# A change to a kernel

A Trainium2 kernel in Tile. Each change is traced through the code before it is run; then its result is given, and at the end why.

## The kernel

This version passes the check below.

~~~python
import math
from contextlib import ExitStack
import numpy as np
import concourse.bass as bass
import concourse.tile as tile
from concourse import mybir
from concourse._compat import with_exitstack
F32 = mybir.dt.float32
F16 = mybir.dt.float16
AF = mybir.ActivationFunctionType
ALU = mybir.AluOpType
AX = mybir.AxisListType
PSUM = bass.MemoryType.PSUM
DRAM = bass.MemoryType.DRAM
H, D, C = 20, 8, 160
S, T, CE = 128, 77, 256
NIP, TT = 4, 73
NG, GH = 7, 3
GW = GH * T
SCALE = 1.0 / math.sqrt(D)
MROW = 96
KST = MROW + H
G = 4
NSTR = 2
OFFSET = 24
ACT_K = ()
NQ = G * S
TOK = G * T
SHUF = [24 + r // D if r < 24 else (r if r < 27 else 24) for r in range(32)]
def nheads(g):
    return min(GH, H - GH * g)
def tile_off(g, i):
    return 0 if i == 0 else nheads(g) * T - 128
def host_consts():
    kmask = np.zeros((72, GH), np.float32)
    for r in range(72):
        kmask[r, (r % 24) // D] = 1.0
    kind = np.zeros((H, NG, GW), np.float16)
    for h in range(H):
        g, j = divmod(h, GH)
        kind[h, g, j * T:(j + 1) * T] = -1.0
    vmask = np.zeros((128, 2, 2, 24), np.float32)
    vinit = np.zeros((128, NG, 2, 32), np.float32)
    for ty, g in ((0, 0), (1, NG - 1)):
        for i in range(2):
            for p in range(128):
                col = tile_off(g, i) + p
                if i == 1 and col < 128:
                    continue
                j = col // T
                vmask[p, ty, i, j * D:(j + 1) * D] = 1.0
    for g in range(NG):
        ty = 1 if g == NG - 1 else 0
        for i in range(2):
            for j in range(GH):
                jj = j if j < nheads(g) else 0
                vinit[:, g, i, 24 + j] = vmask[:, ty, i, jj * D]
    mv1 = np.zeros((128, H, 86), np.float16)
    mv1[:TT, :, 85] = 1.0
    vipm = np.zeros((80, H), np.float32)
    for n in range(NIP):
        for h in range(H):
            vipm[n * H + h, h] = 1.0
    ident = np.eye(128, dtype=np.float32)
    return {"c_kmask": kmask, "c_kind": kind, "c_vmask": vmask.reshape(128, -1), "c_vinit": vinit.reshape(128, -1),
            "c_mv1": mv1.reshape(128, -1), "c_vipm": vipm, "c_ident": ident, "c_ident16": ident.astype(np.float16)}
@with_exitstack
def xattn_kernel(ctx: ExitStack, tc: tile.TileContext, a: dict, out: bass.AP, layers=(0, 1, 2, 3)):
    nc = tc.nc
    x, ctx_t = a["x"], a["ctx_2048"]
    B = x.shape[0]
    NGRP = B // G
    NBT = min(B, 32)
    NA = B // NBT
    pools = {}
    def pool(name, bufs=1, space=None):
        kw = {"space": space} if space is not None else {}
        return ctx.enter_context(tc.tile_pool(name=name, bufs=bufs, **kw))
    cst = pool("cst")
    dram = pool("dram", 1, DRAM)
    psum = pool("psum", 2, PSUM)
    pvp = pool("pvp", 1, PSUM)
    ring = pool("ring")
    pro = ctx.enter_context(ExitStack())
    w = pro.enter_context(tc.tile_pool(name="wpro", bufs=2))
    def ps(tag, shape, dt=F32, bufs=2):
        return psum.tile(shape, dt, name="ps_" + tag, tag=tag, bufs=bufs)
    def ct(name, shape, dt=F32):
        return cst.tile(shape, dt, name=name, tag=name)
    ident = ct("ident", [128, 128])
    ident16 = ct("ident16", [128, 128], F16)
    kmask = ct("kmask", [72, GH])
    nc.sync.dma_start(kmask, a["c_kmask"])
    vmask = ct("vmask", [128, 2, 2, 24])
    vipm = ct("vipm", [80, H])
    fmask = ct("fmask", [S, 1])
    nc.sync.dma_start(ident, a["c_ident"])
    nc.sync.dma_start(ident16, a["c_ident16"])
    nc.sync.dma_start(vmask.rearrange("p a b c -> p (a b c)"), a["c_vmask"])
    nc.sync.dma_start(vipm, a["c_vipm"])
    nc.sync.dma_start(fmask, a["fside_S_0"].rearrange("(s o) -> s o", o=1))
    one16 = ct("one16", [128, 16, 1])
    nc.vector.memset(one16, 1.0)
    nc.scalar.preload_act_table_set("natural_log_exp_and_others")
    kblks, vblks, qss, pvs = [], [], [], []
    for i in range(NSTR):
        kb = ring.tile([128, G, NG, GW], F16, name=f"kb{i}", tag=f"kb{i}")
        for b in range(G):
            (nc.gpsimd if b % 2 else nc.vector).memset(kb[:, b], 0.0)
            nc.sync.dma_start(kb[MROW:KST, b], a["c_kind"])
        kblks.append(kb)
        vb = ring.tile([128, G, NG, 2, 32], F32, name=f"vb{i}", tag=f"vb{i}")
        for b in range(G):
            nc.sync.dma_start(vb[:, b].rearrange("p a b c -> p (a b c)"), a["c_vinit"])
        vblks.append(vb)
        q_ = ring.tile([128, NG, NQ], F16, name=f"qs{i}", tag=f"qs{i}")
        nc.gpsimd.memset(q_, 0.0)
        qss.append(q_)
    for i in range(2):
        p_ = pvp.tile([128, 2, 2, S], F32, name=f"pv{i}", tag=f"pv{i}")
        nc.vector.memset(p_, 1.0)
        pvs.append(p_)
    NP3 = 1
    phis, plos, mvs = [], [], []
    for i in range(NP3):
        ph = ring.tile([128, H, S], F16, name=f"ph{i}", tag=f"ph{i}")
        pl = ring.tile([128, H, S], F16, name=f"pl{i}", tag=f"pl{i}")
        nc.gpsimd.memset(ph, 0.0)
        nc.gpsimd.memset(pl, 0.0)
        phis.append(ph)
        plos.append(pl)
    for i in range(2):
        mh = ring.tile([128, H, 86], F16, name=f"mh{i}", tag=f"mh{i}")
        ml = ring.tile([128, H, 86], F16, name=f"ml{i}", tag=f"ml{i}")
        nc.sync.dma_start(mh.rearrange("p a b -> p (a b)"), a["c_mv1"])
        nc.gpsimd.memset(ml, 0.0)
        mvs.append((mh, ml))
    def load_w(W, transposed):
        kin = W.shape[1] if transposed else W.shape[0]
        nch = (kin + 127) // 128
        dst = w.tile([128, 2, C], F32, name="wld", tag="wld")
        if not transposed:
            for c in range(nch):
                n = min(128, kin - c * 128)
                nc.sync.dma_start(dst[:n, c, :], W[c * 128:c * 128 + n, :])
            return dst
        src = w.tile([128, 2, CE], F32, name="wsrc", tag="wsrc", bufs=1)
        nc.sync.dma_start(src[:, 0, :kin], W[0:128, :])
        nc.sync.dma_start(src[:32, 1, :kin], W[128:160, :])
        for c in range(nch):
            n = min(128, kin - c * 128)
            p_ = ps("M", [128, C])
            nc.tensor.transpose(p_[:n, 0:128], src[:, 0, c * 128:c * 128 + n], ident)
            nc.tensor.transpose(p_[:n, 128:160], src[:32, 1, c * 128:c * 128 + n], ident[:32, :32])
            nc.vector.tensor_copy(dst[:n, c, :], p_[:n])
        return dst
    names = {
        0: ("L0_xattn_to_q_w", "L0_xattn_to_k_w", "L0_xattn_to_v_w", "L0_xattn_to_out_w", "L0_xattn_to_out_b", False),
        1: ("L1_xattn_Wq", "L1_xattn_Wk", "L1_xattn_Wv", "L1_xattn_Wout", "L1_xattn_bout", False),
        2: ("L2_xattn_Wq", "L2_xattn_Wk", "L2_xattn_Wv", "L2_xattn_Wo", "L2_xattn_bo", True),
        3: ("L3_xattn_W_q", "L3_xattn_W_k", "L3_xattn_W_v", "L3_xattn_W_out", "L3_xattn_b_out", False),
    }
    wqh = ct("wqh", [128, 4, NG, 32], F16)
    wql = ct("wql", [128, 4, NG, 32], F16)
    wqr = ct("wqr", [96, 4, NG, 32], F16)
    for t_ in (wqh, wql, wqr):
        nc.gpsimd.memset(t_, 0.0)
    wkh = ct("wkh", [128, 2, 4 * C], F16)
    wkl = ct("wkl", [128, 2, 4 * C], F16)
    wvh = ct("wvh", [128, 2, 4 * C], F16)
    wvl = ct("wvl", [128, 2, 4 * C], F16)
    wo = ct("wo", [128, 3, 2, C])
    nc.gpsimd.memset(wo, 0.0)
    w3 = ct("w3", [128, C])
    w3r = ct("w3r", [128, G, C])
    nc.gpsimd.memset(w3r, 0.0)
    bias3 = ct("bias3", [S, C])
    def padq(t_, l, rows):
        return t_[rows, l, 0:6, 0:24], t_[rows, l, 6, 0:16]
    def gsplit(ap):
        return ap[:, 0:144].rearrange("p (g r) -> p g r", r=24), ap[:, 144:160]
    for l in (3, 0, 1, 2):
        nq, nk, nv, no, nb, tr = names[l]
        dq = load_w(a[nq], tr)
        m0, m1 = gsplit(dq[:, 0, :])
        r0, r1 = gsplit(dq[:32, 1, :])
        for (hi, lo, src_) in ((padq(wqh, l, slice(0, 128)), padq(wql, l, slice(0, 128)), (m0, m1)),):
            for k_ in range(2):
                nc.scalar.copy(hi[k_], src_[k_])
                nc.vector.tensor_tensor(lo[k_], src_[k_], hi[k_], ALU.subtract)
        rh0, rh1 = padq(wqr, l, slice(0, 32)), padq(wqr, l, slice(32, 64))
        rl = padq(wqr, l, slice(64, 96))
        for k_, src_ in enumerate((r0, r1)):
            nc.scalar.copy(rh0[k_], src_)
            nc.scalar.copy(rh1[k_], src_)
            nc.vector.tensor_tensor(rl[k_], src_, rh0[k_], ALU.subtract)
        for nm, hi, lo in ((nk, wkh, wkl), (nv, wvh, wvl)):
            dk = load_w(a[nm], tr)
            sl = slice(l * C, (l + 1) * C)
            nc.scalar.copy(hi[:, :, sl], dk)
            nc.vector.tensor_tensor(lo[:, :, sl], dk, hi[:, :, sl], ALU.subtract)
        if l == 3:
            nc.sync.dma_start(w3, a[no][0:128, :])
            for q_ in range(4):
                nc.sync.dma_start(w3r[32 * q_:32 * q_ + 32, q_, :], a[no][128:160, :])
            nc.sync.dma_start(bias3, a[nb].rearrange("(o c) -> o c", o=1).to_broadcast([S, C]))
        elif not tr:
            for g in range(NG):
                n = nheads(g) * D
                nc.sync.dma_start(wo[32 * (g % 4):32 * (g % 4) + n, l, g // 4, :], a[no][24 * g:24 * g + n, :])
            nc.sync.dma_start(wo[24:25, l, 0, :], a[nb].rearrange("(o c) -> o c", o=1))
        else:
            src = w.tile([128, 2, CE], F32, name="wsrc", tag="wsrc", bufs=1)
            nc.sync.dma_start(src[:, 0, :C], a[no][0:128, :])
            nc.sync.dma_start(src[:32, 1, :C], a[no][128:160, :])
            for g in range(NG):
                n = nheads(g) * D
                p_ = ps("M", [128, C])
                nc.tensor.transpose(p_[:n, 0:128], src[:, 0, 24 * g:24 * g + n], ident)
                nc.tensor.transpose(p_[:n, 128:160], src[:32, 1, 24 * g:24 * g + n], ident[:32, :32])
                nc.vector.tensor_copy(wo[32 * (g % 4):32 * (g % 4) + n, l, g // 4, :], p_[:n])
            nc.sync.dma_start(wo[24:25, l, 0, :], a[nb].rearrange("(o c) -> o c", o=1))
    ipnT = [ct(f"ipnT{i}", [128, 2, NA, 128], F16) for i in range(2)]
    kipd = [dram.tile([C + 8, B, NIP], F16, name=f"kipd{i}", tag=f"kipd{i}") for i in range(2)]
    vipd = dram.tile([NA, NIP, NBT, C], F32, name="vipd", tag="vipd")
    ipT = [w.tile([128, 2, NA, 128], F16, name=f"ipT{i}", bufs=1) for i in range(2)]
    if 3 in layers:
        wkip = load_w(a["L3_xattn_W_k_ip"], False)
        wvip = load_w(a["L3_xattn_W_v_ip"], False)
        wkiph = w.tile([128, 2, C], F16, name="wkiph", bufs=1)
        wkipl = w.tile([128, 2, C], F16, name="wkipl", bufs=1)
        wviph = w.tile([128, 2, C], F16, name="wviph", bufs=1)
        wvipl = w.tile([128, 2, C], F16, name="wvipl", bufs=1)
        for s_, h_, l_ in ((wkip, wkiph, wkipl), (wvip, wviph, wvipl)):
            nc.scalar.copy(h_, s_)
            nc.vector.tensor_tensor(l_, s_, h_, ALU.subtract)
        NT = NIP * NBT
        for i in range(2):
            nc.gpsimd.memset(ipT[i], 0.0)
            nc.gpsimd.memset(ipnT[i], 0.0)
        for ai in range(NA):
            ip = w.tile([128, CE], F32, name="ip", bufs=1)
            for n in range(NIP):
                nc.sync.dma_start(ip[n * NBT:(n + 1) * NBT, :], ctx_t[ai * NBT:(ai + 1) * NBT, TT + n, :])
            sq = w.tile([128, CE], F32, name="ipsq", bufs=1)
            nc.vector.tensor_tensor(sq[:NT], ip[:NT], ip[:NT], ALU.mult)
            ss = w.tile([128, 1], F32, name="ipss", bufs=1)
            nc.vector.tensor_reduce(ss[:NT], sq[:NT], AX.X, ALU.add)
            nc.vector.tensor_scalar(ss[:NT], ss[:NT], 1e-30, None, ALU.max)
            nc.scalar.activation(ss[:NT], ss[:NT], AF.Ln)
            nc.scalar.activation(ss[:NT], ss[:NT], AF.Exp, scale=0.5)
            nc.vector.tensor_scalar(ss[:NT], ss[:NT], 1e-12, None, ALU.max)
            rr = w.tile([128, 1], F32, name="iprr", bufs=1)
            nc.vector.reciprocal(rr[:NT], ss[:NT])
            ipn = w.tile([128, CE], F32, name="ipn", bufs=1)
            nc.vector.tensor_scalar(ipn[:NT], ip[:NT], rr[:NT], None, ALU.mult)
            for src_, dst_ in ((ip, ipT), (ipn, ipnT)):
                h_ = w.tile([128, 2, CE], F16, name="iphl", bufs=1)
                nc.scalar.copy(h_[:NT, 0], src_[:NT])
                nc.vector.tensor_tensor(h_[:NT, 1], src_[:NT], h_[:NT, 0], ALU.subtract)
                for i in range(2):
                    p_ = ps("M", [128, 2, 128], F16)
                    for c in range(2):
                        nc.tensor.transpose(p_[:, c, :NT], h_[:NT, i, c * 128:(c + 1) * 128], ident16[:NT, :NT])
                    nc.vector.tensor_copy(dst_[i][:, :, ai, :NT], p_[:, :, :NT])
        for m0, mn in ((0, 128), (128, 32)):
            p_ = ps("M", [128, NA, 128])
            k_ = 0
            for c in range(2):
                for wt, xt in ((wkiph, ipT[0]), (wkipl, ipT[0]), (wkiph, ipT[1])):
                    nc.tensor.matmul(p_[:mn], wt[:, c, m0:m0 + mn], xt[:, c], start=(k_ == 0), stop=(k_ == 5))
                    k_ += 1
            kh = w.tile([128, NA, NBT, NIP], F16, name="kiph", bufs=1)
            kl = w.tile([128, NA, NBT, NIP], F16, name="kipl", bufs=1)
            for ai in range(NA):
                pv_ = p_[:mn, ai, :NT].rearrange("p (n b) -> p b n", b=NBT)
                nc.scalar.copy(kh[:mn, ai], pv_)
                nc.vector.tensor_tensor(kl[:mn, ai], pv_, kh[:mn, ai], ALU.subtract)
            for i, t_ in enumerate((kh, kl)):
                fl = t_.rearrange("p a b n -> p (a b n)")
                nc.sync.dma_start(kipd[i][m0:m0 + mn].rearrange("r b n -> r (b n)"), fl[:mn])
                if mn == 32:
                    nc.sync.dma_start(kipd[i][C:C + 8].rearrange("r b n -> r (b n)"), fl[0:8])
        for ai in range(NA):
            p_ = ps("M", [128, C])
            k_ = 0
            for c in range(2):
                for wt, xt in ((wviph, ipT[0]), (wvipl, ipT[0]), (wviph, ipT[1])):
                    nc.tensor.matmul(p_, xt[:, c, ai, :], wt[:, c, :], start=(k_ == 0), stop=(k_ == 5))
                    k_ += 1
            vv = w.tile([128, C], F32, name="vipsb", bufs=1)
            nc.vector.tensor_copy(vv[:NT], p_[:NT])
            nc.sync.dma_start(vipd[ai].rearrange("n b c -> (n b) c"), vv[:NT])
    pro.close()
    w = pool("w", 2)
    NDR = NSTR + 1
    kds = [[dram.tile([4 * C + 8, TOK], F16, name=f"kd{i}_{k}", tag=f"kd{i}_{k}") for k in range(2)] for i in range(NDR)]
    vds = [dram.tile([TOK, 4 * C], F32, name=f"vd{i}", tag=f"vd{i}") for i in range(NDR)]
    def do_kv(gi):
        kd, vd = kds[gi % NDR], vds[gi % NDR]
        b0 = gi * G
        cf = ctx_t[b0:b0 + G].rearrange("b t f -> (b t) f")
        cx = w.tile([128, 3, CE], F32, name="cx", bufs=1)
        nc.sync.dma_start(cx[:, 0:2, :], cf[0:256].rearrange("(k p) f -> p k f", p=128))
        nc.sync.dma_start(cx[:52, 2, :], cf[256:308])
        ch = w.tile([128, 2, 3, CE], F16, name="ch", bufs=1)
        cT = [w.tile([128, 2, TOK], F16, name=f"cT{i}", bufs=1) for i in range(2)]
        for (n, sl) in ((128, slice(0, 2)), (52, slice(2, 3))):
            nc.gpsimd.tensor_copy(ch[:n, 0, sl], cx[:n, sl])
            nc.gpsimd.tensor_tensor(ch[:n, 1, sl], cx[:n, sl], ch[:n, 0, sl], ALU.subtract)
        for i in range(2):
            p_ = ps("M", [128, 2, TOK], F16)
            for c in range(2):
                for k_, n in ((0, 128), (1, 128), (2, 52)):
                    nc.tensor.transpose(p_[:, c, k_ * 128:k_ * 128 + n], ch[:n, i, k_, c * 128:(c + 1) * 128], ident16[:n, :n])
            nc.vector.tensor_copy(cT[i], p_)
        for m in range(5):
            p_ = ps("M", [128, TOK])
            k_ = 0
            for c in range(2):
                for wt, xt in ((wkh, cT[0]), (wkl, cT[0]), (wkh, cT[1])):
                    nc.tensor.matmul(p_, wt[:, c, m * 128:(m + 1) * 128], xt[:, c], start=(k_ == 0), stop=(k_ == 5))
                    k_ += 1
            kh = w.tile([128, TOK], F16, name="kh")
            kl = w.tile([128, TOK], F16, name="kl")
            nc.scalar.copy(kh, p_)
            nc.vector.tensor_tensor(kl, p_, kh, ALU.subtract)
            nc.sync.dma_start(kd[0][m * 128:(m + 1) * 128, :], kh)
            nc.sync.dma_start(kd[1][m * 128:(m + 1) * 128, :], kl)
            if m == 4:
                nc.sync.dma_start(kd[0][640:648, :], kh[0:8])
                nc.sync.dma_start(kd[1][640:648, :], kl[0:8])
        for k_, n in ((0, 128), (1, 128), (2, 52)):
            vs = w.tile([128, 4 * C], F32, name="vs", bufs=1)
            for o0, on in ((0, 480), (480, 160)):
                p_ = ps("M", [128, 480])
                i = 0
                for c in range(2):
                    for wt, xt in ((wvh, cT[0]), (wvl, cT[0]), (wvh, cT[1])):
                        nc.tensor.matmul(p_[:n, :on], xt[:, c, k_ * 128:k_ * 128 + n], wt[:, c, o0:o0 + on], start=(i == 0), stop=(i == 5))
                        i += 1
                nc.scalar.copy(vs[:n, o0:o0 + on], p_[:n, :on])
            nc.sync.dma_start(vd[k_ * 128:k_ * 128 + n, :], vs[:n])
        gh = gl = None
        if 3 in layers:
            ai, bb = divmod(b0, NBT)
            p_ = ps("M", [TT, G, T])
            for b in range(G):
                for part in range(2):
                    k_ = 0
                    for c in range(2):
                        for i, j in ((0, 0), (0, 1), (1, 0)):
                            lh = cT[i][:, c, b * T:b * T + TT]
                            if part == 0:
                                nc.tensor.matmul(p_[:, b, 0:TT], lh, cT[j][:, c, b * T:b * T + TT], start=(k_ == 0), stop=(k_ == 5))
                            else:
                                rh = ipnT[j][:, c, ai, :NIP * NBT].rearrange("p (n b) -> p n b", b=NBT)[:, :, bb + b]
                                nc.tensor.matmul(p_[:, b, TT:T], lh, rh, start=(k_ == 0), stop=(k_ == 5))
                            k_ += 1
            gh = w.tile([TT, G, T], F16, name="gh", bufs=2)
            gl = w.tile([TT, G, T], F16, name="gl", bufs=2)
            nc.scalar.copy(gh, p_)
            nc.vector.tensor_tensor(gl, p_, gh, ALU.subtract)
        return gh, gl
    cnt = {"pv": 0, "p3": 0, "mv": 0}
    def nxt(name, lst):
        i = cnt[name]
        cnt[name] += 1
        return lst[i % len(lst)]
    def load_kblk(st, gi, l):
        kd, kb = kds[gi % NDR], kblks[st]
        nt = T if l < 3 else TT
        kc = w.tile([72, NG, TOK], F16, name="kc", bufs=1)
        for sl_, i in ((0, 0), (1, 1), (2, 0)):
            nc.sync.dma_start(kc[24 * sl_:24 * sl_ + 24], kd[i][l * C:l * C + 168, :].rearrange("(g r) t -> r g t", r=24))
        if l == 3:
            ki = w.tile([72, NG, G, NIP], F16, name="ki", bufs=1)
            for sl_, i in ((0, 0), (1, 1), (2, 0)):
                nc.sync.dma_start(ki[24 * sl_:24 * sl_ + 24], kipd[i].rearrange("(g r) b n -> r g b n", r=24)[:, :, gi * G:gi * G + G, :])
        kcv = kc.rearrange("p g (b t) -> p b g t", b=G)
        for j in range(GH):
            ng = NG if j < 2 else NG - 1
            dst, src_, m_ = kb[0:72, :, 0:ng, j * T:j * T + nt], kcv[:, :, 0:ng, 0:nt], kmask[0:72, j:j + 1]
            if j in ACT_K:
                nc.scalar.activation(dst, src_, AF.Copy, scale=m_)
            else:
                nc.vector.tensor_scalar(dst, src_, m_, None, ALU.mult)
            if l == 3:
                nc.vector.tensor_scalar(kb[0:72, :, 0:ng, j * T + TT:(j + 1) * T], ki[:, 0:ng].rearrange("p g b n -> p b g n"), m_, None, ALU.mult)
        return kb
    def load_vblk(st, gi, l):
        vd, vb = vds[gi % NDR], vblks[st]
        vdv = vd.rearrange("(b t) c -> t b c", b=G)[:, :, l * C:(l + 1) * C]
        for i in range(2):
            vf = w.tile([128, G, C], F32, name="vf", bufs=2)
            if i == 0:
                nc.sync.dma_start(vf[0:77], vdv[0:77])
                nc.sync.dma_start(vf[77:128], vdv[0:51])
            else:
                nc.sync.dma_start(vf[0:51], vdv[26:77])
                nc.sync.dma_start(vf[51:128], vdv[0:77])
            for b in range(G):
                nc.gpsimd.tensor_tensor(
                    vb[:, b, 0:6, i, 0:24], vf[:, b, 0:144].rearrange("p (g r) -> p g r", r=24),
                    vmask[:, 0:1, i, :].to_broadcast([128, 6, 24]), ALU.mult)
            nc.gpsimd.tensor_tensor(vb[:, :, 6, i, 0:16], vf[:, :, 144:160], vmask[:, 1:2, i, 0:16].to_broadcast([128, G, 16]), ALU.mult)
        return vb
    def do_q(st, xs, l):
        xhl = w.tile([128, G, 352], F16, name="xhl")
        xT = w.tile([128, 3, NQ], F16, name="xT")
        pA_ = ps("M", [128, 2, NQ], F16)
        pB_ = ps("M", [96, NQ], F16)
        for b2 in range(0, G, 2):
            bs = slice(b2, b2 + 2)
            nc.scalar.copy(xhl[:, bs, 0:128], xs[:, bs, 0:128])
            nc.scalar.copy(xhl[:, bs, 256:288], xs[:, bs, 128:160])
            nc.gpsimd.tensor_tensor(xhl[:, bs, 128:256], xs[:, bs, 0:128], xhl[:, bs, 0:128], ALU.subtract)
            nc.gpsimd.tensor_tensor(xhl[:, bs, 288:320], xs[:, bs, 128:160], xhl[:, bs, 256:288], ALU.subtract)
            nc.gpsimd.tensor_copy(xhl[:, bs, 320:352], xhl[:, bs, 256:288])
            for b in range(b2, b2 + 2):
                for i in range(2):
                    nc.tensor.transpose(pA_[:, i, b * S:(b + 1) * S], xhl[:, b, i * 128:(i + 1) * 128], ident16)
                nc.tensor.transpose(pB_[:, b * S:(b + 1) * S], xhl[:, b, 256:352], ident16)
        nc.scalar.copy(xT[:, 0:2], pA_)
        nc.vector.tensor_copy(xT[0:96, 2], pB_)
        yield
        qs = qss[st]
        qhl = w.tile([128, 2, 2, NQ], F16, name="qhl")
        for hf in range(2):
            gs = range(4 * hf, min(NG, 4 * hf + 4))
            n = 32 * len(gs)
            pq = ps("M", [128, NQ])
            for k_, (wt, rows, sl_) in enumerate(((wqh, 128, 0), (wql, 128, 0), (wqh, 128, 1), (wqr, 96, 2))):
                for g in gs:
                    c0 = 32 * (g % 4)
                    nc.tensor.matmul(pq[c0:c0 + 32, :], wt[:rows, l, g, :], xT[:rows, sl_, :], start=(k_ == 0), stop=(k_ == 3))
            nc.scalar.copy(qhl[:n, 0, hf], pq[:n])
            nc.vector.tensor_tensor(qhl[:n, 1, hf], pq[:n], qhl[:n, 0, hf], ALU.subtract)
        qv = qs.rearrange("p (h g) n -> p g h n", g=4) if NG == 8 else None
        for gb in range(4):
            nh = 2 if gb < 3 else 1
            for slot, t_ in ((0, 0), (1, 0), (2, 1)):
                if nh == 2:
                    nc.sync.dma_start(qs[24 * slot:24 * slot + 24, gb:gb + 5:4, :], qhl[32 * gb:32 * gb + 24, t_, :, :])
                else:
                    nc.sync.dma_start(qs[24 * slot:24 * slot + 24, gb, :], qhl[32 * gb:32 * gb + 24, t_, 0, :])
        yield
    def do_max(qs, kb, l, ipS=None):
        nt = T if l < 3 else TT
        for b2 in range(0, G, 2):
            m16 = w.tile([128, 2, H], F16, name="m16")
            for b in range(b2, b2 + 2):
                for i in range(4):
                    gs = range(2 * i, min(NG, 2 * i + 2))
                    nh = sum(nheads(g) for g in gs)
                    pa = ps("A", [128, 2 * GW])
                    for k_, g in enumerate(gs):
                        wd = nheads(g) * T
                        nc.tensor.matmul(pa[:, k_ * GW:k_ * GW + wd], qs[0:96, g, b * S:(b + 1) * S], kb[0:96, b, g, 0:wd], start=True, stop=True)
                    v = pa[:, 0:nh * T].rearrange("p (h t) -> p h t", t=T)
                    nc.vector.tensor_reduce(m16[:, b - b2, 6 * i:6 * i + nh], v[:, :, 0:nt], AX.X, ALU.max)
                    if ipS is not None:
                        nc.scalar.copy(ipS[:, b, 6 * i:6 * i + nh, :], v[:, :, TT:T])
                if b % 2 == 0:
                    yield
            pm = ps("M", [H, 2, S], F16)
            for k_ in range(2):
                nc.tensor.transpose(pm[:, k_, :], m16[:, k_, :], ident16)
            mT = w.tile([H, 2 * S], F16, name="mT")
            nc.scalar.copy(mT, pm.rearrange("p b s -> p (b s)"))
            nc.sync.dma_start(qs[MROW:KST, :, b2 * S:(b2 + 2) * S], mT[:, None, :].to_broadcast([H, NG, 2 * S]))
            yield
    def do_layer(st, gi, l, xs, xn):
        kb = load_kblk(st, gi, l)
        vb = load_vblk(st, gi, l)
        yield
        yield from do_q(st, xs, l)
        qs = qss[st]
        yield from do_max(qs, kb, l)
        pv = None
        for b in range(G):
            if b % 2 == 0:
                pv = nxt("pv", pvs)
                at = w.tile([128, 2, 2, S], F32, name="at")
            for hf in range(2):
                gs = list(range(4 * hf, min(NG, 4 * hf + 4)))
                for i in range(2):
                    pb = ps("B", [128, 4, S])
                    for k_, g in enumerate(gs):
                        o = tile_off(g, i)
                        nc.tensor.matmul(pb[:, k_, :], kb[0:KST, b, g, o:o + 128], qs[0:KST, g, b * S:(b + 1) * S], start=True, stop=True)
                    P = w.tile([128, 4, S], F32, name="P", bufs=4)
                    nc.scalar.activation(P[:, 0:len(gs)], pb[:, 0:len(gs)], AF.Exp, scale=SCALE)
                    for k_, g in enumerate(gs):
                        c0 = 32 * (g % 4)
                        nc.tensor.matmul(pv[c0:c0 + 27, b % 2, hf, :], vb[:, b, g, i, 0:27], P[:, k_, :], start=(i == 0), stop=(i == 1))
            yield
            if b % 2 == 1:
                t1 = w.tile([128, 512], F32, name="t1", bufs=2)
                nc.vector.transpose(t1, pv.rearrange("p b h s -> p (b h s)"))
                rd = w.tile([128, 16, 3], F32, name="rd", bufs=2)
                tv = t1.rearrange("p (k r) -> p k r", r=32)
                nc.vector.reciprocal(rd, tv[:, :, 24:27])
                tn_ = tv[:, :, 0:24].rearrange("p k (j d) -> p k j d", d=D)
                nc.gpsimd.tensor_tensor(tn_, tn_, rd[:, :, :, None].to_broadcast([128, 16, 3, D]), ALU.mult)
                nc.vector.tensor_copy(tv[:, :, 24:25], one16)
                nc.vector.transpose(at.rearrange("p b h s -> p (b h s)"), t1)
                po = ps("M", [128, 2, C])
                for k_ in range(2):
                    nc.tensor.matmul(po[:, k_, :], at[:, k_, 0, :], wo[:, l, 0, :], start=True, stop=False)
                    nc.tensor.matmul(po[:, k_, :], at[0:96, k_, 1, :], wo[0:96, l, 1, :], start=False, stop=True)
                nc.vector.tensor_tensor(xn[:, b - 1:b + 1], po, xs[:, b - 1:b + 1], ALU.add)
                yield
    def do_layer3(st, gi, xs, gh, gl):
        b0 = gi * G
        ai, bb = divmod(b0, NBT)
        kb = load_kblk(st, gi, 3)
        vd = vds[gi % NDR]
        v3 = w.tile([TT, G, C], F32, name="v3", bufs=1)
        nc.sync.dma_start(v3, vd.rearrange("(b t) c -> t b c", b=G)[0:TT, :, 3 * C:4 * C])
        vip = w.tile([80, G, C], F32, name="vip", bufs=1)
        for n in range(NIP):
            srcd = vipd[ai, n, bb:bb + G, :]
            nc.sync.dma_start(vip[n * H:(n + 1) * H], srcd[None].to_broadcast([H, G, C]))
        for b in range(G):
            vv = vip[:, b].rearrange("p (h d) -> p h d", d=D)
            nc.gpsimd.tensor_tensor(vv, vv, vipm[:, :, None].to_broadcast([80, H, D]), ALU.mult)
        ipS = w.tile([128, G, H, NIP], F32, name="ipS", bufs=1)
        yield
        yield from do_q(st, xs, 3)
        qs = qss[st]
        yield from do_max(qs, kb, 3, ipS)
        sm = w.tile([128, G, H, 13], F32, name="sm", bufs=1)
        nsq = w.tile([128, G, H], F32, name="nsq", bufs=1)
        for b in range(G):
            nc.gpsimd.tensor_tensor(xs[:, b], xs[:, b], bias3, ALU.add)
        for b in range(G):
            mh, ml = nxt("mv", mvs)
            nc.vector.tensor_copy(mh[0:TT, :, 0:T], gh[:, b:b + 1, :].to_broadcast([TT, H, T]))
            nc.vector.tensor_copy(ml[0:TT, :, 0:T], gl[:, b:b + 1, :].to_broadcast([TT, H, T]))
            vv = v3[:, b].rearrange("p (h d) -> p h d", d=D)
            nc.gpsimd.tensor_copy(mh[0:TT, :, 77:85], vv)
            nc.gpsimd.tensor_tensor(ml[0:TT, :, 77:85], vv, mh[0:TT, :, 77:85], ALU.subtract)
            ph, pl = phis[cnt["p3"] % NP3], plos[cnt["p3"] % NP3]
            cnt["p3"] += 1
            PA = w.tile([128, H, TT], F32, name="PA", bufs=1)
            for i in range(4):
                gs = range(2 * i, min(NG, 2 * i + 2))
                nh = sum(nheads(g) for g in gs)
                pa = ps("A", [128, 2 * GW])
                for k_, g in enumerate(gs):
                    wd = nheads(g) * T
                    nc.tensor.matmul(pa[:, k_ * GW:k_ * GW + wd], qs[0:KST, g, b * S:(b + 1) * S], kb[0:KST, b, g, 0:wd], start=True, stop=True)
                v = pa[:, 0:nh * T].rearrange("p (h t) -> p h t", t=T)
                nc.scalar.activation(PA[:, 6 * i:6 * i + nh, :], v[:, :, 0:TT], AF.Exp, scale=SCALE)
            yield
            for i in range(5):
                pb = ps("B", [TT, 4, S])
                for k_ in range(4):
                    g, j = divmod(4 * i + k_, GH)
                    nc.tensor.matmul(pb[:, k_, :], kb[0:KST, b, g, j * T:j * T + TT], qs[0:KST, g, b * S:(b + 1) * S], start=True, stop=True)
                P = w.tile([TT, 4, S], F32, name="P3", bufs=2)
                nc.scalar.activation(P, pb, AF.Exp, scale=SCALE)
                hsl = slice(4 * i, 4 * i + 4)
                nc.scalar.copy(ph[0:TT, hsl], P)
                nc.gpsimd.tensor_tensor(pl[0:TT, hsl], P, ph[0:TT, hsl], ALU.subtract)
            yield
            for i in range(4):
                pk = ps("A", [128, 5, 86])
                for k_ in range(5):
                    h = 5 * i + k_
                    nc.tensor.matmul(pk[:, k_, :], ph[:, h, :], mh[:, h, :], start=True, stop=False)
                    nc.tensor.matmul(pk[:, k_, :], ph[:, h, :], ml[:, h, :], start=False, stop=False)
                    nc.tensor.matmul(pk[:, k_, :], pl[:, h, :], mh[:, h, :], start=False, stop=True)
                hsl = slice(5 * i, 5 * i + 5)
                tmp = w.tile([128, TT], F16, name="tmp", bufs=2)
                for k_ in range(5):
                    h = 5 * i + k_
                    nc.vector.scalar_tensor_tensor(tmp, pk[:, k_, 0:TT], 1.0, PA[:, h, :], ALU.mult, ALU.mult, accum_out=nsq[:, b, h:h + 1])
                nc.scalar.copy(sm[:, b, hsl, :], pk[:, :, TT:86])
            yield
        den = sm[:, :, :, 12]
        nrm = w.tile([128, G, H], F32, name="nrm", bufs=1)
        nc.vector.tensor_scalar(nsq, nsq, 1e-30, None, ALU.max)
        nc.scalar.activation(nrm, nsq, AF.Ln)
        nc.scalar.activation(nrm, nrm, AF.Exp, scale=0.5)
        nc.vector.scalar_tensor_tensor(nrm, den, 1e-12, nrm, ALU.mult, ALU.max)
        r2 = w.tile([128, G, H], F32, name="r2", bufs=1)
        nc.vector.reciprocal(r2, nrm)
        u = w.tile([128, G, NIP, H], F32, name="u", bufs=1)
        mx = w.tile([128, G, H], F32, name="mx", bufs=1)
        for b in range(G):
            nc.vector.tensor_tensor(u[:, b].rearrange("p n h -> p h n"), sm[:, b, :, 0:4], r2[:, b, :, None].to_broadcast([128, H, NIP]), ALU.mult)
            nc.vector.scalar_tensor_tensor(u[:, b].rearrange("p n h -> p h n"), ipS[:, b], 2.0 * SCALE, u[:, b].rearrange("p n h -> p h n"), ALU.mult, ALU.add)
            nc.vector.tensor_reduce(mx[:, b], u[:, b].rearrange("p n h -> p h n"), AX.X, ALU.max)
            nc.vector.tensor_tensor(u[:, b], u[:, b], mx[:, b:b + 1, :].to_broadcast([128, NIP, H]), ALU.subtract)
        nc.scalar.activation(u, u, AF.Exp, scale=0.5)
        sm2 = w.tile([128, G, H], F32, name="sm2", bufs=1)
        for b in range(G):
            nc.vector.tensor_reduce(sm2[:, b], u[:, b].rearrange("p n h -> p h n"), AX.X, ALU.add)
        rs = w.tile([128, G, H], F32, name="rs", bufs=1)
        nc.vector.reciprocal(rs, sm2)
        nc.vector.tensor_scalar(rs, rs, fmask, None, ALU.mult)
        rdn = w.tile([128, G, H], F32, name="rdn", bufs=1)
        nc.vector.reciprocal(rdn, den)
        tn = w.tile([128, G, H, D], F32, name="tn", bufs=1)
        for b in range(G):
            nc.vector.tensor_tensor(u[:, b], u[:, b], rs[:, b:b + 1, :].to_broadcast([128, NIP, H]), ALU.mult)
            nc.vector.tensor_tensor(tn[:, b], sm[:, b, :, 4:12], rdn[:, b, :, None].to_broadcast([128, H, D]), ALU.mult)
        yield
        pp = ps("M", [80, G, S])
        for b in range(G):
            nc.tensor.transpose(pp[:, b, :], u[:, b].rearrange("p n h -> p (n h)"), ident)
        pT = w.tile([80, G, S], F32, name="pT", tag="P", bufs=4)
        nc.scalar.copy(pT, pp)
        t0 = ps("M", [128, G, S])
        t1 = ps("M", [128, S])
        for b in range(G):
            tb = tn[:, b].rearrange("p h d -> p (h d)")
            nc.tensor.matmul(t0[:, b, :], tb[:, 0:128], ident, start=True, stop=False)
            nc.tensor.matmul(t0[:, b, :], vip[:, b, 0:128], pT[:, b, :], start=False, stop=True)
        for b in range(G):
            tb = tn[:, b].rearrange("p h d -> p (h d)")
            nc.tensor.matmul(t1[32 * b:32 * b + 32, :], tb[:, 128:160], ident, start=True, stop=False)
        for b in range(G):
            nc.tensor.matmul(t1[32 * b:32 * b + 32, :], vip[:, b, 128:160], pT[:, b, :], start=False, stop=True)
        at0 = w.tile([128, G, S], F32, name="at0", tag="at")
        at1 = w.tile([128, S], F32, name="at1", bufs=1)
        nc.scalar.copy(at0, t0)
        nc.vector.tensor_copy(at1, t1)
        yield
        for b2 in range(0, G, 2):
            po = ps("M", [128, 2, C])
            for k_ in range(2):
                b = b2 + k_
                nc.tensor.matmul(po[:, k_, :], at0[:, b, :], w3, start=True, stop=False)
                nc.tensor.matmul(po[:, k_, :], at1, w3r[:, b, :], start=False, stop=True)
            nc.vector.tensor_tensor(xs[:, b2:b2 + 2], po, xs[:, b2:b2 + 2], ALU.add)
        nc.sync.dma_start(out[gi * G:(gi + 1) * G].rearrange("b s c -> s b c"), xs)
        yield
    def xtile():
        return w.tile([128, G, C], F32, name="xs", tag="xs", bufs=2 * NSTR)
    def prep(gi):
        gg = do_kv(gi)
        xs = xtile()
        nc.sync.dma_start(xs, x[gi * G:(gi + 1) * G].rearrange("b s c -> s b c"))
        return gg, xs
    def stream(st):
        todo = list(range(st, NGRP, NSTR))
        if not todo:
            return
        nxt_ = prep(todo[0])
        yield
        for k_, gi in enumerate(todo):
            (gh, gl), xs = nxt_
            for l in layers:
                if l < 3:
                    xn = xtile()
                    yield from do_layer(st, gi, l, xs, xn)
                    xs = xn
                else:
                    if k_ + 1 < len(todo):
                        nxt_ = prep(todo[k_ + 1])
                        yield
                    yield from do_layer3(st, gi, xs, gh, gl)
            if 3 not in layers:
                nc.sync.dma_start(out[gi * G:(gi + 1) * G].rearrange("b s c -> s b c"), xs)
                if k_ + 1 < len(todo):
                    nxt_ = prep(todo[k_ + 1])
    live = [stream(st) for st in range(NSTR)]
    lag = [OFFSET * st for st in range(NSTR)]
    step = 0
    while any(s_ is not None for s_ in live):
        for st, s_ in enumerate(live):
            if s_ is None or step < lag[st]:
                continue
            try:
                next(s_)
            except StopIteration:
                live[st] = None
        step += 1
_INS = ["x", "ctx_2048", "fside_S_0",
        "L0_xattn_to_q_w", "L0_xattn_to_k_w", "L0_xattn_to_v_w", "L0_xattn_to_out_w", "L0_xattn_to_out_b",
        "L1_xattn_Wq", "L1_xattn_Wk", "L1_xattn_Wv", "L1_xattn_Wout", "L1_xattn_bout",
        "L2_xattn_Wq", "L2_xattn_Wk", "L2_xattn_Wv", "L2_xattn_Wo", "L2_xattn_bo",
        "L3_xattn_W_q", "L3_xattn_W_k", "L3_xattn_W_v", "L3_xattn_W_k_ip", "L3_xattn_W_v_ip", "L3_xattn_W_out", "L3_xattn_b_out"]
def kernel(**inputs):
    import concourse.bacc as _bacc
    from concourse.bass_utils import run_bass_kernel_spmd as _run
    nc = _bacc.Bacc("TRN2", target_bir_lowering=False, num_devices=1)
    arrays, args = {}, {}
    feed = {n: np.ascontiguousarray(inputs[n]) for n in _INS}
    feed.update(host_consts())
    for name, v in feed.items():
        arrays[f"in_{name}"] = v
        args[name] = nc.dram_tensor(f"in_{name}", v.shape, mybir.dt.from_np(v.dtype), kind="ExternalInput").ap()
    o = nc.dram_tensor("out_0", tuple(feed["x"].shape), F32, kind="ExternalOutput").ap()
    with tile.TileContext(nc) as tc:
        xattn_kernel(tc, args, o)
    r = _run(nc, [arrays], core_ids=[0])
    return r.results[0]["out_0"]
~~~

## The check

Each version is built for the chip and then run in the instruction-level simulator with its race detector on. The run must end, and the outputs must be finite and agree with the reference within bounds. A version can fail by a data race, a semaphore race, a deadlock, NaN or inf, wrong values, a read of memory that it has not written, or a refusal by the build. The simulator fills memory that was never written with NaN and refuses most reads of bytes that still belong to an earlier tile. Tile gives a tile its slot at its first write; tiles of one tag take their slots in the order in which the code first writes them, while other ready work may be reordered; a deadlock over slots is found when the kernel is built.

## Change 1, to the kernel above

~~~diff
--- before.py
+++ after.py
@@ -22,7 +22,7 @@
 KST = MROW + H
 G = 4
 NSTR = 2
-OFFSET = 24
+OFFSET = 12
 ACT_K = ()
 NQ = G * S
 TOK = G * T
~~~

### Trace

1. The diff has one hunk: `OFFSET = 24` becomes `OFFSET = 12`. It is read only in `lag = [OFFSET * st for st in range(NSTR)]`, giving lags [0, 12]. No shape, operand, mask or byte count changes. What moves is the program order in which the two generators emit work, and so the order of first writes for tags shared by both streams: `ps` tags A, B, M and the `w` tags, many with `bufs=1`.

2. Resumptions of one stream, counted from r=0. r=0 is `prep`. A layer below 3 yields once after the loads, twice in `do_q`, four times in `do_max` (one at each even b, one after each pair), four times per b, and twice after odd b: 13. Layers 0, 1, 2 are r=1..13, 14..26, 27..39. With another group in `todo`, r=40 is the next `prep`. Layer 3 is then r=41 loads, 42-43 `do_q`, 44-47 `do_max`, 48-59 three per b, 60 the normalisation, 61 `pp`/`t0`/`t1`, 62 output. With only one group per stream, every layer 3 number drops by one in both streams, so the relative positions stay.

3. Old lag: stream 1 reaches its layer 3 loads at step 41+24=65, after stream 0's last layer 3 resumption at 62. Stream 1 ends at step 86, and stream 0's next layer 3 starts at r=103. The single-buffered layer 3 tiles therefore never overlapped in program order. New lag: stream 1's loads come at step 53 and its `do_max` at steps 56-59, while stream 0 is still in layer 3 until 62. Is an overlap by itself fatal?

4. `v3`, with `bufs=1`: stream 1 first writes it at step 53; stream 0 last reads its own at r=57, `vv = v3[:, b]` for b=3. The second DMA must wait for that release. Nothing in stream 0 depends on stream 1's `v3`, so this wait alone delays without closing a cycle. `vip` is similar: stream 0 reads it at r=61 in `vip[:, b, 0:128]`, and stream 1's DMA simply waits, with other ready work free to go ahead.

5. `ipS`, also `bufs=1`, is more serious because its writer holds a PSUM slot. Stream 0 first writes its `ipS` at r=44. Its last reads are at r=60: `nc.vector.scalar_tensor_tensor(u[:, b]..., ipS[:, b], 2.0 * SCALE, ...)`. Stream 1 first writes its `ipS` at step 56 (its r=44): `nc.scalar.copy(ipS[:, b, 6 * i:6 * i + nh, :], v[:, :, TT:T])`, where `v` views `pa`, a tag A tile. That copy cannot run until stream 0's `ipS` is released, so `pa` cannot be released either.

6. Tag A has `bufs=2`. At step 56 stream 0 runs first (r=56, `pk` for b=2, four A tiles), then stream 1 emits four A tiles for b=0. The first two of these get the two slots once the b=2 `pk` tiles are released; each is also read by the `ipS` copy. Those copies wait, so both slots stay taken and the third A tile of stream 1 waits.

7. Does stream 0 still need tag A before it can release `ipS`? Step 57 is r=57: `pa = ps("A", [128, 2 * GW])` four times for b=3, feeding `PA`. Step 59 is r=59: `pk = ps("A", [128, 5, 86])`, which yields `nsq[:, 3]` and `sm[:, 3]`. At r=60 `nrm`, `r2` and then `u` need all of `nsq` and `den`. So stream 0's reads of `ipS` need A tiles whose first writes come after stream 1's step 56 tiles. Tiles of one tag are first written in code order, so they cannot pass ahead of the waiting third A tile.

8. The cycle: stream 1's `ipS` copy waits for release of stream 0's `ipS`; that waits for r=60; r=60 waits for A tiles of r=57 and r=59; those wait behind stream 1's A tiles; those wait for the `ipS` copy. Reordering other ready work does not break it, since each link is a data dependence, a slot, or the order within a tag.

9. Remaining places: constants, PSUM footprint and SBUF totals do not depend on `OFFSET`. The persistent `qs`, `kb` and `vb` are per stream, while shared `mvs` and `phis` get tracked dependences. The batch size is not printed; the cycle needs at least two groups, `NGRP` of 2 or more, which two streams and `NSTR`-strided groups imply.

10. Ranking: the slot cycle over `ipS` and tag A holds on every schedule and is found when the kernel is built, before any value is computed. No data race or wrong value can be met earlier. The forecast is a deadlock.

Verdict before the run: it deadlocks (chance of passing: 4 in 100).

### Result

The version deadlocked.

~~~text
DeadlockException: Deadlock detected!
Tile vip_3993 (needed by I-3994, InstDMACopy from kernel.py::524) is waiting for a slot of tag 'vip' (without tag= or offset=, a tile's tag is its name) of pool 'w' (bufs=1); all of that tag's slots are held by vip_2971.
Tile kc_5652 (needed by I-5653, InstDMACopy from kernel.py::375) is waiting for a slot of tag 'kc' (without tag= or offset=, a tile's tag is its name) of pool 'w' (bufs=1); all of that tag's slots are held by kc_4733.
Tile v3_7363 (needed by I-7364, InstDMACopy from kernel.py::520) is waiting for a slot of tag 'v3' (without tag= or offset=, a tile's tag is its name) of pool 'w' (bufs=1); all of that tag's slots are held by v3_3991.
Tile ch_8080 (needed by I-8083, InstTensorCopy from kernel.py::309) is waiting for a slot of tag 'ch' (without tag= or offset=, a tile's tag is its name) of pool 'w' (bufs=1); all of that tag's slots are held by ch_7122.
Tile ki_8375 (needed by I-8376, InstDMACopy from kernel.py::379) is waiting for a slot of tag 'ki' (without tag= or offset=, a tile's tag is its name) of pool 'w' (bufs=1); all of that tag's slots are held by ki_7353.
Tile cx_11513 (needed by I-11514, InstDMACopy from kernel.py::304) is waiting for a slot of tag 'cx' (without tag= or offset=, a tile's tag is its name) of pool 'w' (bufs=1); all of that tag's slots are held by cx_8077.
Tile gh_3879 (needed by I-3881, InstTensorCopy from kernel.py::362) is waiting for a slot of tag 'gh' (without tag= or offset=, a tile's tag is its name) of pool 'w' (bufs=2); all of that tag's slots are held by gh_1238, gh_2921.
Tile ipS_4002 (needed by I-4240, InstTensorCopy from kernel.py::463) is waiting for a slot of tag 'ipS' (without tag= or offset=, a tile's tag is its name) of pool 'w' (bufs=1); all of that tag's slots are held by ipS_2980.
Tile ps_A_4246 (needed by I-4247, InstMatmult from kernel.py::459) is waiting for a slot of tag 'A' of pool 'psum' (bufs=2); all of that tag's slots are held by ps_A_4236, ps_A_4241.
[cut]
~~~

## Why change 1 failed

Another version passed the same check. Against the failing version:

~~~diff
--- before.py
+++ after.py
@@ -22,7 +22,7 @@
 KST = MROW + H
 G = 4
 NSTR = 2
-OFFSET = 12
+OFFSET = 30
 ACT_K = ()
 NQ = G * S
 TOK = G * T
~~~

The shorter lag puts stream 1's `do_max` of layer 3 at steps 56 to 59 (44 + 12 onward), while stream 0's layer 3 runs to step 62. `ipS` has `bufs=1`. Stream 0 holds it until `ipS[:, b], 2.0 * SCALE` at resumption 60, which needs `nsq` and `den` for all four b, hence the tag A tiles of b=3 (`pa` at step 57, `pk` at step 59).

Stream 1's four A tiles of step 56 come earlier in code order. Its `nc.scalar.copy(ipS[:, b, ...` (I-4240) waits for `ipS_2980`, so `ps_A_4236` and `ps_A_4241` stay held and `ps_A_4246` waits. The b=3 tiles cannot pass it: tiles of one tag are first written in code order, a rule from the check. Which stream owns each id is likely, since the message prints only names; its list is cut, and the `vip`, `v3` and `kc` lines are likely waits behind this cycle.

`OFFSET = 30` cures it: stream 1's layer 3 starts at step 71 and ends at 92, before stream 0's next at 103. At 24 the passing kernel had 65 to 86.

On a chip. The build stops while the instructions are being ordered, so no program exists and nothing reaches a chip.

The trace in hindsight. Steps 5 to 8 decided it: `ipS` with one slot, tag A with two, and stream 0's later A tiles queued behind stream 1's. The message confirms the waits of steps 5 and 6, with `ipS_4002`, `ps_A_4246` and its two holders; the wait of stream 0's b=3 tiles in step 7 is not among the printed lines and follows from code order.

Recounted: 41 to 62 for layer 3, 53 and 56 to 59 for stream 1, 86 and 103 for the old lag all hold. Step 2 is false in "four times per b": the loop has one plain yield per b, four in all; 1 + 2 + 4 + 4 + 2 still gives 13.

Step 10's "holds on every schedule" agrees with the stop at build. Step 9's unprinted batch size is settled as enough groups, since the layer 3 tiles of two streams appear. Its claim that two streams imply `NGRP` of 2 or more is false, since `if not todo:` lets a stream return with no group. No second fault was named.

To carry over. When a change alters the lag between interleaved generators, count resumptions to see whether their phases with `bufs=1` tiles now overlap. Then check whether a PSUM tile whose reader waits for such a slot stands, in code order of its tag, before tiles the slot's holder still needs.
